# A change to a kernel

A Trainium2 kernel in raw Bass. Each change is traced through the code before it is run; then its result is given, and at the end why.

## The inputs

From the reference program:

~~~python
kernel_name = 'mk_perceiver_d2_seqx_r2_b53e89'
~~~

The reference program's inputs, by name, type and shape:

~~~text
x: float32 [32, 32, 512]
ctx_1024: float32 [32, 257, 512]
L0_attn_w_qkv: float32 [1536, 512]
L0_attn_w_proj: float32 [512, 512]
L0_attn_q_norm_w: float32 [32]
L0_attn_k_norm_w: float32 [32]
L0_ffn_gate_w: float32 [512, 32]
L0_ffn_gate_b: float32 [32]
L0_ffn_w1: float32 [32, 512, 2048]
L0_ffn_b1: float32 [32, 2048]
L0_ffn_w2: float32 [32, 2048, 512]
L0_ffn_b2: float32 [32, 512]
L1_xattn_Wq: float32 [512, 512]
L1_xattn_bq: float32 [512]
L1_xattn_Wk: float32 [512, 512]
L1_xattn_bk: float32 [512]
L1_xattn_Wv: float32 [512, 512]
L1_xattn_bv: float32 [512]
L1_xattn_Wo: float32 [512, 512]
L1_xattn_bo: float32 [512]
L1_attn_norm_g: float32 [512]
L1_attn_norm_b: float32 [512]
L1_attn_qw: float32 [512, 512]
L1_attn_kw: float32 [512, 512]
L1_attn_vw: float32 [512, 512]
L1_attn_ow: float32 [512, 512]
L1_attn_ob: float32 [512]
L1_attn_ffn_norm_g: float32 [512]
L1_attn_ffn_norm_b: float32 [512]
L1_attn_w1: float32 [1024, 512]
L1_attn_b1: float32 [1024]
L1_attn_w2: float32 [512, 1024]
L1_attn_b2: float32 [512]
L1_ffn_w_freq_real: float32 [512, 512]
L1_ffn_w_freq_imag: float32 [512, 512]
L1_ffn_bias: float32 [512]
~~~

## The kernel

This version passes the check below. Parts that the changes do not touch are left out, as marked.

~~~python
import numpy as np
from contextlib import ExitStack
import concourse.bass as bass
from concourse import mybir
B, T, D = 32, 32, 512
# ... lines 6 to 11 stand in the diff
KD = D // P
SC = 86
SJ = 3
SL = S - 2 * SC
E, F = 32, 2048
CAP = 77
# ... lines 18 to 28 left out
class Steps:
    def __init__(self, eng, sem):
        self.eng, self.sem, self.base, self.per, self.i, self.k = eng, sem, 0, 0, None, 0
    def loop(self, i, per, first):
        self.base += self.k - first * per
        self.i, self.per, self.k = i, per, 0
# ... lines 35 to 38 left out
    def step(self, ins):
        ins.then_inc(self.sem, 1)
        self.k += 1
        at = self.base + self.k
        self.eng.wait_ge(self.sem, at if self.i is None else self.i * self.per + at)
def weave(main, side, after):
    left = list(after)
    for n, _ in enumerate(main):
# ... lines 47 to 50 left out
    for _ in side:
        raise AssertionError("a piece is left")
def run(stage):
    for _ in stage:
        pass
def interleave(order, **stages):
    for key in order:
        if key in stages:
            next(stages[key], None)
    for key, stage in stages.items():
        for _ in stage:
            raise AssertionError(f"a piece of {key} is left")
# ... lines 63 to 69 stand in the diff
            return st.enter_context(nc.semaphore(name))
        WORDS = 53160
        arena = st.enter_context(nc.sbuf_tensor("arena", [P, WORDS], fp32))
        ps = st.enter_context(nc.psum_tensor("ps", [P, 8, 512], fp32))
        uidx = st.enter_context(nc.sbuf_tensor("uidx", [P, 2, 2, NT], u32))
        def view(off, *dims):
            n = int(np.prod(dims))
            assert off + n <= WORDS, (off, dims)
            a = arena[:, off:off + n]
            if len(dims) == 2:
                a = a.rearrange("p (a b) -> p a b", a=dims[0])
            if len(dims) == 3:
                a = a.rearrange("p (a b c) -> p a b c", a=dims[0], b=dims[1])
            if len(dims) == 4:
                a = a.rearrange("p (a b c d) -> p a b c d", a=dims[0], b=dims[1], c=dims[2])
            return a
        class Region:
            def __init__(self, off, size):
                self.at, self.end = off, off + size
            def take(self, *dims):
                n = int(np.prod(dims))
                assert self.at + n <= self.end, (dims, self.at + n - self.end)
                self.at += n
                return view(self.at - n, *dims)
        keep = Region(0, WORDS)
        x_sb = keep.take(NT, D)
        xhat = keep.take(NT, D)
        M_sb = keep.take(KD, D)
        id_sb, tri_sb, ones_sb, gones_sb = (keep.take(P) for _ in range(4))
        causal_sb, iotad_sb = keep.take(T), keep.take(E)
        gw_sb, gb_sb = keep.take(KD, E), keep.take(E)
# ... lines 101 to 106 stand in the diff
        RW = KD * F
        ring_off = [[keep.at + (2 * a + b) * RW for b in range(2)] for a in range(2)]
        w1_sb = [view(ring_off[s][0], KD, F) for s in range(2)]
# ... lines 110 to 125 stand in the diff
        ms, rs = rA.take(2 * H), rA.take(2 * H)
        xn0, xnT0, xn1 = rA.take(D), rA.take(KD, P), rA.take(D)
        qT = rA.take(HG, P)
        Kbd = rA.take(NB, HG, P)
        vA = rA.take(D)
        sA, pA, pT = rA.take(H, T), rA.take(H, T), rA.take(H, T)
# ... lines 132 to 137 stand in the diff
        pm1, pm2, rv1, rv2, rv3 = (W.take(NT) for _ in range(5))
        kk, pos, val, gidx, sidx = (W.take(2, NT) for _ in range(5))
        W = Region(work_off, work_size)
        hT = [W.take(FT, CAP) for _ in range(2)]
        xeT = [W.take(KD, CAPP) for _ in range(2)]
# ... lines 143 to 150 stand in the diff
        wqkv1_sb, ow_sb = rC.take(KD, 3 * D), rC.take(KD, D)
        rC = Region(ring_off[1][0], RW)
        fw1_sb, fw2_sb = rC.take(KD, F2), rC.take(FT2, D)
        W = Region(work_off, work_size)
        ctxT_c = W.take(2, KD, SC * SJ)
# ... lines 156 to 162 stand in the diff
        ssq, nrm = W.take(2), W.take(2)
        rC = Region(ring_off[1][1], RW)
# ... lines 165 to 172 left out
        hT2 = qk1.rearrange("p a (f t) -> p (a f) t", t=P)
        qkT1, v1 = rC.take(2, KD, P), rC.take(D)
# ... lines 175 to 183 stand in the diff
        x1_ps, g_rdy, hA_rdy, hTA_ps, hTA_rdy, gated_ps = (sem(n) for n in (
            "x1_ps", "g_rdy", "hA_rdy", "hTA_ps", "hTA_rdy", "gated_ps"))
        qkv_ps, sq_rdy, vA_rdy, ms_rdy, rs_rdy, qkr_rdy = (sem(n) for n in (
            "qkv_ps", "sq_rdy", "vA_rdy", "ms_rdy", "rs_rdy", "qkr_rdy"))
        qkT_ps, qkT_rdy, s_ps, sA_rdy, pA_rdy, PTb_rdy, oTA_ps, oTA_rdy, proj_ps, gate_ps, lg_rdy, bd_zero = (sem(n) for n in (
            "qkT_ps", "qkT_rdy", "s_ps", "sA_rdy", "pA_rdy", "PTb_rdy", "oTA_ps", "oTA_rdy", "proj_ps", "gate_ps", "lg_rdy", "bd_zero"))
        pr_sub, pr_exp, oh_rdy, cnt_ps, idx_rdy, scattered = (sem(n) for n in (
            "pr_sub", "pr_exp", "oh_rdy", "cnt_ps", "idx_rdy", "scattered"))
        w1_in, w2_in, b2_in, xe_in, y_stored = ([sem(f"{n}{s}") for s in range(2)] for n in (
# ... lines 193 to 199 stand in the diff
                             "v_ps", "v_ev", "pt_ps", "pt_ev", "pv_ps", "oT_c"))
        wo_ps, gs_rdy, gst_ps, gv_rdy, grs_rdy = (sem(n) for n in (
            "wo_ps", "gs_rdy", "gst_ps", "gv_rdy", "grs_rdy"))
        qkv1_ps, ssq_rdy, ssc_rdy, nrm_rdy, v1_rdy, q1_rdy, k1_rdy, qkT1_ps, qkT1_rdy, st_ps, PTd_rdy = (
            sem(n) for n in ("qkv1_ps", "ssq_rdy", "ssc_rdy", "nrm_rdy", "v1_rdy", "q1_rdy", "k1_rdy",
                             "qkT1_ps", "qkT1_rdy", "st_ps", "PTd_rdy"))
# ... lines 206 to 213 stand in the diff
        PLAN_A = "agzawwgagzgagzaa"
        PLAN_C = [0, 2, 4, 5, 8, 10, 11, 13, 15, 17, 19, 20, 21, 23, 25, 26, 27, 29]
# ... lines 216 to 221 left out
        def rows(ap):
            return ap.rearrange("(k p) n -> p k n", p=P)
# ... lines 224 to 233 stand in the diff
            with eng.Fori(2, NT - 1) as i:
                if my is not None:
                    my.loop(i, per, 2)
                interleave(PLAN_A, a=scored(i), g=gated(i + 1), z=attended(i - 1), w=routed(i - 2))
# ... lines 238 to 244 stand in the diff
            if keys0 is not None:
                keys0()
            weave(cross(0, True), head(1), PLAN_C[N_TAIL:])
            with eng.Fori(1, NT - 1) as i:
                if my is not None:
                    my.loop(i, per, 1)
                weave(cross(i, True), chain(tail(i - 1), head(i + 1)), PLAN_C)
            if my is not None:
                my.leave(NT - 1)
            weave(cross(NT - 1, False), tail(NT - 2), PLAN_C[:N_TAIL])
            run(tail(NT - 1))
# ... lines 256 to 279 stand in the diff
                                 ctxT[NB * i + b].rearrange("k p s -> p k s")).then_inc(ctxT_in, 16)
            def load_ctx(i):
                for b in range(NB):
                    sp.dma_start(ctx_sb[0:SC, b, 0:2, :],
                                 ctx[NB * i + b, 0:2 * SC, :].rearrange("(j p) d -> p j d", p=SC)
                                 ).then_inc(ctx_in, 16)
# ... lines 286 to 296 stand in the diff
                after(h_ps, NHB * (e - 1))
                sp.dma_start(w1_sb[s], rows(w1[e])).then_inc(w1_in[s], 16)
                after(y_ps, e - 1)
                sp.dma_start(w2_sb[s], rows(w2[e])).then_inc(w2_in[s], 16)
            def load_rows(e, s):
                wait(sp, xeT_ps, e - 1)
                sp.dma_start(xe_sb[s][0:CAP, :], xe_dram[bass.ts(e, CAP), :]).then_inc(xe_in[s], 16)
                wait(sp, y_rdy, e - 1)
                sp.dma_start(b2_sb[s][0:CAP, :],
# ... lines 306 to 338 stand in the diff
                    load_ctxc(NB * i + b, b % 2)
                if more:
                    for b in range(2):
                        sp.wait_ge(v_ps, SJ * (NB * i + (b + 3)))
                        load_ctxc(NB * i + (NB + b), b)
            def store(i):
                sp.wait_ge(out_rdy, i + 1)
# ... lines 346 to 354 left out
            sp.wait_ge(stored, 16 * NT)
        @block.gpsimd
        def _(pool):
            pool.memset(zeros, 0.0).then_inc(zeros_set, 1)
# ... lines 359 to 365 left out
            def gated(i):
# ... lines 367 to 373 left out
            def scored(i):
# ... lines 375 to 381 left out
            def attended(i):
                yield
                yield
                norm_root(2, i)
                yield
# ... lines 387 to 394 stand in the diff
                        out=xe_dram, out_offset=bass.IndirectOffsetOnAxis(ap=uidx[:, 0, k, i:i + 1], axis=0),
                        in_=xhat[:, i, :], in_offset=None, bounds_check=E * CAP - 1, oob_is_err=False
                    ).then_inc(scattered, 16)
            def store_y(e, s):
                pool.wait_ge(y_rdy, e + 1)
                pool.dma_start(y_dram[bass.ts(e, CAP), :], y_sb[s][0:CAP, :]).then_inc(y_stored[s], 16)
# ... lines 401 to 403 left out
            for s in range(2):
                pool.wait_ge(y_stored[s], 16 * (E // 2))
            for i in range(NT):
                for k in range(2):
# ... lines 408 to 414 stand in the diff
                yield
                yield
            def cross(i, more):
                for _ in range(8 * NB):
                    yield
            def tail(i):
# ... lines 421 to 439 left out
        def _(act):
            my = Steps(act, act_step)
            def xT_out(a, n, bank, gain=None, shift=None, dst=xnT):
# ... lines 443 to 447 left out
                for k in range(KD):
                    ins = act.activation(dst[:, k, :], ps[:, bank, k * P:(k + 1) * P], ACT.Identity,
                                         bias=shift[:, k:k + 1], scale=gain[:, k:k + 1])
                    if k == KD - 1:
# ... lines 452 to 463 stand in the diff
                yield
                act.wait_ge(x1_ps, i + 1)
                act.activation(g_sb, ps[:, 1, 0:S], ACT.Gelu_apprx_tanh).then_inc(g_rdy, 1)
# ... lines 467 to 470 left out
                act.activation(hTA[0:SL, 2, :], ps[0:SL, 0, 2 * P:3 * P], ACT.Copy).then_inc(hTA_rdy, 1)
                yield
                yield
            def scored(i):
# ... lines 475 to 482 left out
                act.activation(vA, ps[:, 6, :], ACT.Copy).then_inc(vA_rdy, 1)
# ... lines 484 to 494 left out
            def attended(i):
                act.wait_ge(sA_rdy, i + 1)
                act.activation(pA, sA, ACT.Exp).then_inc(pA_rdy, 1)
                yield
                act.wait_ge(oTA_ps, i + 1)
                act.activation(oTA, ps[:, 7, :].rearrange("p (k t) -> p k t", k=KD), ACT.Copy).then_inc(oTA_rdy, 1)
                yield
                yield
            def routed(i):
                xT_out(2, i, 7)
# ... lines 505 to 513 stand in the diff
                act.activation(xeT[s][:, :, 0:CAP], ps[:, 6 + s, 0:KD * CAP].rearrange("p (k c) -> p k c", k=KD),
                               ACT.Copy).then_inc(xeT_rdy, 1)
            def hidden_out(e, s):
                for g in range(NHB):
                    act.wait_ge(hb_rdy, NHB * e + (g + 1))
# ... lines 519 to 528 left out
            def head(i):
# ... lines 530 to 533 left out
            def keys_out(bb):
                for m in range(KD):
                    act.wait_ge(k_ps, KD * bb + (m + 1))
                    act.activation(kT_c[:, m, :], ps[:, bK(m), 0:S], ACT.Identity,
                                   bias=bk_sb[:, m:m + 1], scale=1.0).then_inc(k_ev, 1)
                    if m == 1:
                        yield
            def cross(i, more):
                for b in range(NB):
                    bb = NB * i + b
                    for g in range(HG):
                        act.wait_ge(nmx_rdy, HG * bb + (g + 1))
                        act.activation(P_c[:, g, :], ps[:, bS(g), 0:S], ACT.Exp, bias=nmx[:, g:g + 1],
                                       scale=SCALE, accum_out=smc[:, g:g + 1]).then_inc(exp_c, 1)
# ... lines 548 to 562 left out
            def tail(i):
# ... lines 564 to 582 left out
                act.activation(oT1, ps[:, 7, :], ACT.Copy).then_inc(oT1_rdy, 1)
# ... lines 584 to 597 left out
                yield
# ... lines 599 to 605 stand in the diff
            TT, TS, STT = dve.tensor_tensor, dve.tensor_scalar, dve.scalar_tensor_tensor
            def bc(ap, *shape):
                return ap.broadcast_to(list(shape))
            def layer_norm(a, src, dst, n, done=None):
# ... lines 610 to 613 left out
                TS(veps, mv[:, 1:2], LN_EPS, None, ALU.add).then_inc(ln_stats[a], 1)
                dve.wait_ge(ln_rstd[a], n + 1)
                ins = TS(dst, src, mv[:, 0:1], rstd, ALU.subtract, ALU.mult)
                if done is None:
# ... lines 618 to 641 stand in the diff
                dve.wait_ge(g_rdy, i + 1)
                TT(hA, g_sb, ps[:, 1, 0:S], ALU.mult).then_inc(hA_rdy, 1)
                yield
                yield
                dve.wait_ge(gated_ps, i + 1)
                TT(xt, xt, ps[:, 2, :], ALU.add)
                layer_norm(1, xt, xn1, i, xn_rdy[1])
# ... lines 649 to 654 stand in the diff
                TS(ms, ms, 1.0 / DH, RMS_EPS, ALU.mult, ALU.add).then_inc(ms_rdy, 1)
# ... lines 656 to 667 left out
                TT(qkr, ropeA, ropeB, ALU.add).then_inc(qkr_rdy, 1)
                yield
                yield
# ... lines 671 to 676 stand in the diff
                my.step(dve.reduce_max(mxA, sA, AX.X))
                TT(sA, sA, bc(mxA.unsqueeze(2), P, H, T), ALU.subtract).then_inc(sA_rdy, 1)
                dve.wait_ge(pA_rdy, i + 1)
                my.step(dve.reduce_sum(sumA, pA, AX.X))
                my.step(dve.reciprocal(rsA, sumA))
                my.step(TT(pA, pA, bc(rsA.unsqueeze(2), P, H, T), ALU.mult))
                my.step(dve.transpose(pT.rearrange("p h t -> p (h t)"), pA.rearrange("p h t -> p (h t)")))
                for b in range(NB):
                    dve.tensor_copy(PTb[q4[b], :, q4[b]], pT[q4[b]]).then_inc(PTb_rdy, 1)
                yield
                yield
                dve.wait_ge(proj_ps, i + 1)
                TT(xt, xt, ps[:, 7, :], ALU.add)
                layer_norm(2, xt, xn, i, xn_rdy[2])
                my.step(TS(tile_of(xhat, i), xt, mv[:, 0:1], rstd, ALU.subtract, ALU.mult))
                yield
            def routed(i):
                yield
# ... lines 695 to 701 stand in the diff
                return bc(v.unsqueeze(2), P, NT, E)
            iota3 = bc(iotad_sb.unsqueeze(1), P, NT, E)
            step(dve.reduce_max(rv1, lg, AX.X))
            TT(t_a, lg, over_e(rv1), ALU.subtract).then_inc(pr_sub, 1)
# ... lines 706 to 709 left out
            for k, (oh, pm) in enumerate(((oh1, pm1), (oh2, pm2))):
# ... lines 711 to 715 left out
                if k == 0:
# ... lines 717 to 722 stand in the diff
            step(TT(wts[:, 1, :], pm2, rv2, ALU.mult))
            step(dve.memset(off_sb[:, 0, :], 0.0))
            for s in range(2):
# ... lines 726 to 735 stand in the diff
            step(TS(val, pos, float(CAP), None, ALU.is_lt))
# ... lines 737 to 741 left out
            step(TT(sidx, gidx, val, ALU.add))
# ... lines 743 to 748 stand in the diff
                    dve.wait_ge(h_ps, NHB * e + (g + 1))
                    fs = slice(g * HB, (g + 1) * HB)
                    TT(hT[s][:, fs, :], ps[:, g, 0:HB * CAPP].rearrange("p (f c) -> p f c", c=CAPP)[:, :, 0:CAP],
                       bc(tile_of(b1_sb, e)[:, fs].unsqueeze(2), P, HB, CAP), ALU.add).then_inc(hb_rdy, 1)
                dve.wait_ge(b2_in[s], 16 * i + 16)
                dve.wait_ge(y_ps, e + 1)
                wait(dve, y_stored[s], 16 * i)
                TT(y_sb[s][0:CAP, :], ps[0:CAP, 4 + s, :], b2_sb[s][0:CAP, :], ALU.add).then_inc(y_rdy, 1)
            for s in range(2):
                expert(s, s, 0)
# ... lines 759 to 772 stand in the diff
                dve.reduce_sum(gs[:, H:2 * H], t1.rearrange("p (g c) -> p g c", g=H), AX.X).then_inc(gs_rdy, 1)
            def group_norm(src, n, bank):
# ... lines 775 to 778 left out
                TS(gvar, gvar, 0.0, GN_EPS, ALU.max, ALU.add).then_inc(gv_rdy, 1)
# ... lines 780 to 782 left out
                TT(xn.rearrange("p (g c) -> p g c", g=H), t1.rearrange("p (g c) -> p g c", g=H),
                   bc(grs.unsqueeze(2), P, H, DH), ALU.mult).then_inc(xn_rdy[1], 1)
            def head(i):
# ... lines 786 to 790 left out
                for q in range(HQ):
                    dve.tensor_copy(Qbd[q4[q], :, :, q4[q]],
                                    qTs[q4[q]].rearrange("p g (b t) -> p b g t", b=NB)).then_inc(Qbd_rdy, 1)
                yield
            def cross(i, more):
                for b in range(NB):
                    bb = NB * i + b
# ... lines 798 to 827 left out
            def tail(i):
# ... lines 829 to 865 left out
                dve.wait_ge(spec_ps, i + 1)
# ... lines 867 to 873 stand in the diff
                for n, (lhsT, rhs) in enumerate(pairs):
                    ins = pe.matmul(dst, lhsT, rhs, start=(n == 0), stop=(n == len(pairs) - 1))
                if last is not None:
                    ins.then_inc(last, 1)
            def chunk(k):
                return slice(k * P, (k + 1) * P)
            def transposes(a, src, n, bank):
                pe.wait_ge(xn_rdy[a], n + 1)
# ... lines 882 to 901 stand in the diff
                yield
# ... lines 903 to 923 left out
                ins.then_inc(gated_ps, 1)
                yield
            def scored(i):
# ... lines 927 to 932 stand in the diff
                    group(ps[:, 4 + a, :], [(xnT[:, k, :], wqkv0_sb[:, k, a * D:(a + 1) * D]) for k in range(KD)],
# ... lines 934 to 952 left out
            def attended(i):
                yield
                pe.wait_ge(PTb_rdy, NB * i + NB)
                pe.wait_ge(vA_rdy, i + 1)
                wait(pe, lg_rdy, i)
                for g in range(HG):
                    for q in range(HQ):
                        h = HQ * g + q
                        ins = pe.matmul(ps[q4[q], 7, chunk(g)], vA[:, h * DH:(h + 1) * DH], PTb[:, h, :],
                                        start=True, stop=True)
                ins.then_inc(oTA_ps, 1)
                yield
                pe.wait_ge(oTA_rdy, i + 1)
# ... lines 966 to 981 stand in the diff
                    ins = pe.transpose(ps[:, 6 + s, k * CAP:(k + 1) * CAP], xe_sb[s][0:CAP, chunk(k)],
# ... lines 983 to 992 left out
            def result(e, s, i):
                pe.wait_ge(w2_in[s], 16 * i + 16)
                wait(pe, y_rdy, e - 1)
                for f in range(FT):
                    if f % HB == 0:
                        pe.wait_ge(hT_rdy, NHB * e + (f // HB + 1))
                    ins = pe.matmul(ps[0:CAP, 4 + s, :], hT[s][:, f, :], w2_sb[s][:, f, :],
                                    start=(f == 0), stop=(f == FT - 1))
                ins.then_inc(y_ps, 1)
# ... lines 1002 to 1010 left out
            pair(0)
# ... lines 1012 to 1018 stand in the diff
                yield
# ... lines 1020 to 1024 left out
            def keys(i, b, before):
                bb = NB * i + b
                pe.wait_ge(ctxc_in[b % 2], 32 * i + 16 * (b // 2 + 1))
                for m in range(KD):
                    if before is not None:
                        pe.wait_ge((v_ev, v_ev, pt_ev, pt_ev)[m], SJ * before + (2, 3, 1, 2)[m])
                    group(ps[:, bK(m), 0:S],
                          [(WkT_sb[:, k, chunk(m)], ctxT_c[:, b % 2, k, 0:S]) for k in range(KD)], k_ps)
                    if m == 1:
                        yield
            def cross(i, more):
                pe.wait_ge(Qbd_rdy, HQ * i + HQ)
                for b in range(NB):
                    bb = NB * i + b
# ... lines 1039 to 1079 left out
            def tail(i):
# ... lines 1081 to 1101 left out
                for a in range(2):
                    if a:
                        pe.wait_ge(PTd_rdy, 2 * NB * i + NB)
# ... lines 1105 to 1110 left out
                pe.wait_ge(PTd_rdy, 2 * NB * i + 2 * NB)
# ... lines 1112 to 1121 left out
                group_sums(2 * i + 1, 6)
                yield
# ... lines 1124 to 1129 stand in the diff
                          f1_ps if f == FT2 - 1 else None)
# ... lines 1131 to 1135 left out
                yield
# ... lines 1137 to 1150 stand in the diff
    c["ones"] = np.ones((P, P), np.float32)
    c["gones"] = ((p[:, None] // T == p[None, :] // T) / float(T * D // H)).astype(np.float32)
    t = np.arange(T)
    c["causal"] = np.tile(np.where(t[None, :] <= t[:, None], 0.0, -1e30).astype(np.float32), (NB, 1))
    c["iotad"] = np.tile((E - np.arange(E)).astype(np.float32), (P, 1))
    freqs = (np.float32(32.0) ** (-np.arange(0, DH, 2, dtype=np.float32) / DH)).astype(np.float32)
    rot = (t.astype(np.float32)[:, None] * freqs[None, :]).astype(np.float32)
    cos, sin = np.cos(rot).astype(np.float32), np.sin(rot).astype(np.float32)
    c["cosT"] = np.tile(np.concatenate([cos, cos], 1), (NB, 1))
    c["sinS"] = np.tile(np.concatenate([-sin, sin], 1), (NB, 1))
# ... lines 1161 to 1166 left out
    c["decay"] = np.tile(dec, (NB, 1, 1))
# ... lines 1168 to 1170 left out
def kernel(**inputs):
# ... lines 1172 to 1175 left out
    qkw = np.stack([a["L0_attn_q_norm_w"], a["L0_attn_k_norm_w"]])
# ... lines 1177 to 1198 left out
    for name, v in laid.items():
        v = np.ascontiguousarray(v)
        arrays[f"in_{name}"] = v
        aps[name] = nc.dram_tensor(f"in_{name}", v.shape, mybir.dt.from_np(v.dtype), kind="ExternalInput").ap()
    aps["out"] = nc.dram_tensor("out_0", (B * T, D), fp32, kind="ExternalOutput").ap()
    aps["xe_dram"] = nc.dram_tensor("xe_rows", (E * CAP, D), fp32).ap()
    aps["y_dram"] = nc.dram_tensor("y_rows", (E * CAP, D), fp32).ap()
# ... lines 1206 to 1208 left out
~~~

## The check

Each version is built for the chip and then run in the instruction-level simulator with its race detector on. The run must end, and the outputs must be finite and agree with the reference within bounds. A version can fail by a data race, a semaphore race, a deadlock, NaN or inf, wrong values, a read of memory that it has not written, or a refusal by the build. The simulator fills memory that was never written with NaN and refuses most reads of bytes that still belong to an earlier tile.

## Change 1, to the kernel above

~~~diff
--- before.py
+++ after.py
@@ -6,6 +6,7 @@
 S = 257
 P = 128
 NT = B * T // P
+HD = D // 2 + 1
 NB = P // T
 H, DH = 16, 32
 HG, HQ = 4, 4
@@ -63,7 +64,7 @@
 def perceiver_kernel(nc, x, ctx, ctxT, wqkv0T, wproj0T, qkw, qkw_sw, cosT, sinS, gate_w, gate_b,
                      w1, b1, w2, b2, WqT, bq, WkT, bk, WvT, bv, WoT, bo,
                      gng, gnb, wqkv1T, owT, ob, fng, fnb, fw1T, fb1, fw2T, fb2,
-                     Wr, Wi, fbias, dftC, dftS, dftN, ident, tri, ones, gones, causal,
+                     Wr, Wi, fbias, dftC, dftS, ident, tri, ones, gones, causal,
                      decay, iotad, out, xe_dram, y_dram):
     with ExitStack() as st:
         def sem(name):
@@ -101,6 +102,7 @@
         lg = keep.take(NT, E)
         wts = keep.take(2, NT)
         b1_sb = keep.take(E, FT)
+        bq_sb, bk_sb = keep.take(KD), keep.take(KD)
         mv, stats, rstd, veps = keep.take(2), keep.take(6), keep.take(1), keep.take(1)
         half_sb = keep.take(2 * H)
         xn, xnT = keep.take(D), keep.take(KD, P)
@@ -110,16 +112,16 @@
         w2_sb = [view(ring_off[s][1], FT, D) for s in range(2)]
         work_off = keep.at + 4 * RW
         work_size = WORDS - work_off
-        rM = Region(ring_off[0][0], 2 * RW)
-        C_sb, S_sb, N_sb, Wr_sb, Wi_sb, ATr, ATi = (rM.take(KD, D) for _ in range(7))
         rA = Region(ring_off[1][0], RW)
         wqkv0_sb, wproj0_sb = rA.take(KD, 3 * D), rA.take(KD, D)
         rA = Region(ring_off[1][1], RW)
         ctx_sb = rA.take(NB, SJ, D)
+        rA.take(2 * DH)
         CW, SW = rA.take(2, DH), rA.take(2, DH)
         cos_sb, sin_sb, qkw_sb, qkws_sb = rA.take(DH), rA.take(DH), rA.take(2, DH), rA.take(2, DH)
         W = Region(work_off, work_size)
-        ctxT_sb = W.take(NB, KD, SC * SJ)
+        ctxT_sb = W.take(NB, KD, S)
+        zeros = W.take(4, D)
         rA = Region(ring_off[0][0], 2 * RW)
         g_sb, hA, hTA = rA.take(S), rA.take(S), rA.take(SJ, P)
         qkn, ropeA, ropeB, qkr, sq = (rA.take(2 * H, DH) for _ in range(5))
@@ -132,6 +134,11 @@
         mxA, sumA, rsA = rA.take(H), rA.take(H), rA.take(H)
         PTb = rA.take(H, P)
         oTA = rA.take(KD, P)
+        rM = Region(ring_off[1][1], RW)
+        Wr_sb, Wi_sb = rM.take(KD, D), rM.take(KD, D)
+        C_sb, S_sb = rM.take(KD, HD), rM.take(KD, HD)
+        rM = Region(ring_off[1][0], RW)
+        ATr, ATi, tmpM = rM.take(KD, D), rM.take(KD, D), rM.take(2, HD)
         W = Region(work_off, work_size)
         prob, t_a, t_b, oh1, oh2, cnt = (W.take(NT, E) for _ in range(6))
         off_sb = W.take(NT, E)
@@ -143,8 +150,7 @@
         y_sb = [W.take(D) for _ in range(2)]
         b2_sb = [W.take(D) for _ in range(2)]
         xe_sb = [W.take(D) for _ in range(2)]
-        zeros = view(ring_off[1][0], 4, D)
-        yg = view(ring_off[1][1], 2 * NT, D)
+        yg = view(ring_off[1][0], 2 * NT, D)
         rC = Region(ring_off[0][0], RW)
         WkT_sb, WvT_sb, WqT_sb, WoT_sb = (rC.take(KD, D) for _ in range(4))
         rC = Region(ring_off[0][1], RW)
@@ -156,7 +162,7 @@
         PTd = W.take(H, P)
         bv_sb, bo_sb, ob_sb, fb2_sb, fbias_sb = (W.take(D) for _ in range(5))
         decay_sb = W.take(H, T)
-        bq_sb, bk_sb, gng_sb, gnb_sb, fng_sb, fnb_sb = (W.take(KD) for _ in range(6))
+        gng_sb, gnb_sb, fng_sb, fnb_sb = (W.take(KD) for _ in range(4))
         fb1_sb = W.take(FT2)
         gs, gvar = W.take(2 * H), W.take(H)
         gm, g2, grs = (W.take(H) for _ in range(3))
@@ -175,9 +181,11 @@
         oT1 = v1
         consts_in, x_in, dft_in, wA_in, wC_in, b1_in = (sem(n) for n in (
             "consts_in", "x_in", "dft_in", "wA_in", "wC_in", "b1_in"))
+        x0_in, id_in = sem("x0_in"), sem("id_in")
         pads_zero, zeros_set, xe_zeroed, half_set = (sem(n) for n in ("pads_zero", "zeros_set", "xe_zeroed", "half_set"))
         dve_step, act_step = sem("dve_step"), sem("act_step")
-        at_ps, at_sb, m_ps, m_sb = sem("at_ps"), sem("at_sb"), sem("m_ps"), sem("m_sb")
+        at_ps, at_tmp, at_sb, m_ps, m_tmp, m_sb = (sem(n) for n in (
+            "at_ps", "at_tmp", "at_sb", "m_ps", "m_tmp", "m_sb"))
         ln_stats, ln_rstd, xn_rdy, xT_ps, xT_rdy = ([sem(f"{n}{a}") for a in range(3)] for n in (
             "ln_stats", "ln_rstd", "xn_rdy", "xT_ps", "xT_rdy"))
         ctxT_in, ctx_in = sem("ctxT_in"), sem("ctx_in")
@@ -193,7 +201,7 @@
             "w1_in", "w2_in", "b2_in", "xe_in", "y_stored"))
         xeT_ps, xeT_rdy, h_ps, hb_rdy, hT_rdy, y_ps, y_rdy = (sem(n) for n in (
             "xeT_ps", "xeT_rdy", "h_ps", "hb_rdy", "hT_rdy", "y_ps", "y_rdy"))
-        gathered, moe_added = sem("gathered"), sem("moe_added")
+        gathered, gathered0, moe_added, wK_in, wF_in = (sem(n) for n in ("gathered", "gathered0", "moe_added", "wK_in", "wF_in"))
         ctxc_in = [sem(f"ctxc_in{s}") for s in range(2)]
         q_ps, Qbd_rdy, k_ps, k_ev, sc_ps, nmx_rdy, exp_c, pn_rdy, v_ps, v_ev, pt_ps, pt_ev, pv_ps, oT_c = (
             sem(n) for n in ("q_ps", "Qbd_rdy", "k_ps", "k_ev", "sc_ps", "nmx_rdy", "exp_c", "pn_rdy",
@@ -206,8 +214,8 @@
         oT1_ps, oT1_rdy, ow_ps, f1_ps, f1_rdy, f2_ps, spec_ps, out_rdy, stored = (sem(n) for n in (
             "oT1_ps", "oT1_rdy", "ow_ps", "f1_ps", "f1_rdy", "f2_ps", "spec_ps", "out_rdy", "stored"))
         SCALE = DH ** -0.5
-        N_CONST = 8
-        WA, WC = 6, 20
+        N_CONST = 7
+        WA, WK, WC, WF = 6, 3, 16, 2
         q4 = [slice(32 * q, 32 * q + 32) for q in range(4)]
         HB = 4
         NHB = FT // HB
@@ -224,10 +232,13 @@
         def wait(eng, s, value):
             if not (isinstance(value, int) and value <= 0):
                 eng.wait_ge(s, value)
+        def first_at(eng, i, tile, s, value):
+            if isinstance(i, int) and i == tile:
+                eng.wait_ge(s, value)
         def chain(*stages):
             for stage in stages:
                 yield from stage
-        def phase_a(eng, gated, scored, attended, routed, my, per):
+        def phase_a(eng, gated, scored, attended, routed, spectral, my, per):
             run(gated(0))
             interleave(PLAN_A, a=scored(0), g=gated(1))
             interleave(PLAN_A, a=scored(1), g=gated(2), z=attended(0))
@@ -238,7 +249,7 @@
             if my is not None:
                 my.leave(NT - 1)
             interleave(PLAN_A, a=scored(NT - 1), z=attended(NT - 2), w=routed(NT - 3))
-            interleave(PLAN_A, z=attended(NT - 1), w=routed(NT - 2))
+            interleave("zwwmzzm", z=attended(NT - 1), w=routed(NT - 2), m=spectral)
             run(routed(NT - 1))
         def phase_c(eng, head, cross, tail, my, per, keys0=None):
             run(head(0))
@@ -256,24 +267,8 @@
         block = st.enter_context(nc.Block())
         @block.sync
         def _(sp):
-            for dst, src in ((C_sb, dftC), (Wr_sb, Wr), (S_sb, dftS), (Wi_sb, Wi), (N_sb, dftN)):
-                sp.dma_start(dst, rows(src)).then_inc(dft_in, 16)
-            for dst, src in ((id_sb, ident), (tri_sb, tri), (ones_sb, ones), (gones_sb, gones),
-                             (causal_sb, causal), (iotad_sb, iotad), (gw_sb, rows(gate_w)),
-                             (gb_sb, gate_b.partition_broadcast(P))):
-                sp.dma_start(dst, src).then_inc(consts_in, 16)
-            sp.dma_start(x_sb, x.rearrange("(i p) d -> p i d", p=P)).then_inc(x_in, 16)
-            sp.wait_ge(zeros_set, 1)
-            for e in range(0, E, 4):
-                sp.dma_start(xe_dram[e * CAP:(e + 4) * CAP, :].rearrange("(e c) d -> c e d", c=CAP),
-                             zeros[0:CAP, :, :]).then_inc(xe_zeroed, 16)
-            sp.wait_ge(xe_zeroed, 16 * (E // 4))
-            sp.dma_start(wqkv0_sb, rows(wqkv0T)).then_inc(wA_in, 16)
-            sp.dma_start(wproj0_sb, rows(wproj0T)).then_inc(wA_in, 16)
-            for dst, src in ((cos_sb, cosT), (sin_sb, sinS), (qkw_sb, qkw.partition_broadcast(P)),
-                             (qkws_sb, qkw_sw.partition_broadcast(P))):
-                sp.dma_start(dst, src).then_inc(wA_in, 16)
-            sp.dma_start(b1_sb, b1).then_inc(b1_in, 16)
+            sp.dma_start(x_sb[:, 0, :], x[0:P, :]).then_inc(x0_in, 16)
+            sp.dma_start(id_sb, ident).then_inc(id_in, 16)
             def load_ctxT(i):
                 for b in range(NB):
                     sp.dma_start(ctxT_sb[:, b, :, 0:S],
@@ -286,11 +281,27 @@
                     sp.dma_start(ctx_sb[0:SL, b, 2, :], ctx[NB * i + b, 2 * SC:S, :]).then_inc(ctx_in, 16)
             load_ctxT(0)
             load_ctx(0)
+            for dst, src in ((wqkv0_sb, rows(wqkv0T)), (cos_sb, cosT), (sin_sb, sinS),
+                             (qkw_sb, qkw.partition_broadcast(P)), (qkws_sb, qkw_sw.partition_broadcast(P)),
+                             (wproj0_sb, rows(wproj0T))):
+                sp.dma_start(dst, src).then_inc(wA_in, 16)
+            sp.dma_start(x_sb[:, 1:NT, :], x[P:, :].rearrange("(i p) d -> p i d", p=P)).then_inc(x_in, 16)
+            for dst, src in ((causal_sb, causal), (gw_sb, rows(gate_w)), (gb_sb, gate_b.partition_broadcast(P)),
+                             (tri_sb, tri), (ones_sb, ones), (gones_sb, gones), (iotad_sb, iotad)):
+                sp.dma_start(dst, src).then_inc(consts_in, 16)
+            sp.dma_start(b1_sb, b1).then_inc(b1_in, 16)
+            sp.wait_ge(zeros_set, 1)
+            for e in range(0, E, 4):
+                sp.dma_start(xe_dram[e * CAP:(e + 4) * CAP, :].rearrange("(e c) d -> c e d", c=CAP),
+                             zeros[0:CAP, :, :]).then_inc(xe_zeroed, 16)
             with sp.Fori(1, NT) as i:
                 sp.wait_ge(x1_ps, i)
                 load_ctxT(i)
                 sp.wait_ge(gated_ps, i)
                 load_ctx(i)
+            sp.wait_ge(gated_ps, NT)
+            for dst, src in ((Wr_sb, Wr), (C_sb, dftC), (Wi_sb, Wi), (S_sb, dftS)):
+                sp.dma_start(dst, rows(src)).then_inc(dft_in, 16)
             def load_expert(e, s, i):
                 def after(sm, value):
                     wait(sp, sm, value)
@@ -306,33 +317,36 @@
                              b2[bass.ts(e, 1), :].rearrange("a d -> (a d)").partition_broadcast(CAP)
                              ).then_inc(b2_in[s], 16)
             sp.wait_ge(gate_ps, NT)
-            for s in range(2):
-                load_expert(s, s, 0)
+            load_expert(0, 0, 0)
             sp.wait_ge(scattered, 16 * 2 * NT)
             for s in range(2):
                 load_rows(s, s)
+            sp.wait_ge(m_sb, 2 * KD)
+            load_expert(1, 1, 0)
             with sp.Fori(1, E // 2) as i:
                 for s in range(2):
                     load_expert(2 * i + s, s, i)
                     load_rows(2 * i + s, s)
-            sp.wait_ge(h_ps, NHB * E)
-            sp.wait_ge(y_ps, E)
+            def load_c(sm, *pairs):
+                for dst, src in pairs:
+                    sp.dma_start(dst, src).then_inc(sm, 16)
+            sp.wait_ge(h_ps, NHB * (E - 1))
+            load_c(wK_in, (WkT_sb, rows(WkT)), (bk_sb, bk), (bq_sb, bq))
+            load_c(wC_in, (WvT_sb, rows(WvT)), (WqT_sb, rows(WqT)), (WoT_sb, rows(WoT)))
+            sp.wait_ge(y_ps, E - 1)
+            load_c(wC_in, (wqkv1_sb, rows(wqkv1T)), (ow_sb, rows(owT)))
+            def load_ctxc(bb, s):
+                sp.dma_start(ctxT_c[:, s, :, 0:S], ctxT[bb].rearrange("k p s -> p k s")).then_inc(ctxc_in[s], 16)
+            load_ctxc(0, 0)
             for s in range(2):
                 sp.wait_ge(y_stored[s], 16 * (E // 2))
-            for dst, src in ((WkT_sb, rows(WkT)), (WvT_sb, rows(WvT)), (WqT_sb, rows(WqT)),
-                             (bq_sb, bq), (bk_sb, bk), (bv_sb, bv.partition_broadcast(P)),
-                             (WoT_sb, rows(WoT)), (bo_sb, bo.partition_broadcast(P)),
-                             (wqkv1_sb, rows(wqkv1T)), (gng_sb, gng), (gnb_sb, gnb),
-                             (decay_sb, decay), (ow_sb, rows(owT)), (ob_sb, ob.partition_broadcast(P)),
-                             (fng_sb, fng), (fnb_sb, fnb), (fb1_sb, fb1),
-                             (fw1_sb, rows(fw1T)), (fw2_sb, rows(fw2T)),
-                             (fb2_sb, fb2.partition_broadcast(P)),
-                             (fbias_sb, fbias.partition_broadcast(P))):
-                sp.dma_start(dst, src).then_inc(wC_in, 16)
-            def load_ctxc(bb, s):
-                sp.dma_start(ctxT_c[:, s, :, 0:S], ctxT[bb].rearrange("k p s -> p k s")).then_inc(ctxc_in[s], 16)
-            for s in range(2):
-                load_ctxc(s, s)
+            load_ctxc(1, 1)
+            load_c(wC_in, (bv_sb, bv.partition_broadcast(P)), (bo_sb, bo.partition_broadcast(P)),
+                   (gng_sb, gng), (gnb_sb, gnb), (decay_sb, decay), (ob_sb, ob.partition_broadcast(P)),
+                   (fng_sb, fng), (fnb_sb, fnb), (fb1_sb, fb1), (fb2_sb, fb2.partition_broadcast(P)),
+                   (fbias_sb, fbias.partition_broadcast(P)))
+            sp.wait_ge(moe_added, 2 * NT)
+            load_c(wF_in, (fw1_sb, rows(fw1T)), (fw2_sb, rows(fw2T)))
             def tile_c(i, more):
                 for b in range(2, NB):
                     sp.wait_ge(v_ps, SJ * (NB * i + (b - 1)))
@@ -387,8 +401,9 @@
             def routed(i):
                 yield
                 yield
-            phase_a(pool, gated, scored, attended, routed, None, None)
+            phase_a(pool, gated, scored, attended, routed, iter(()), None, None)
             pool.wait_ge(idx_rdy, 2)
+            pool.wait_ge(xe_zeroed, 16 * (E // 4))
             for i in range(NT):
                 for k in range(2):
                     pool.indirect_dma_start(
@@ -408,7 +423,7 @@
                     pool.indirect_dma_start(
                         out=yg[:, 2 * i + k, :], out_offset=None, in_=y_dram,
                         in_offset=bass.IndirectOffsetOnAxis(ap=uidx[:, 1, k, i:i + 1], axis=0)
-                    ).then_inc(gathered, 16)
+                    ).then_inc(gathered if i else gathered0, 16)
             def head(i):
                 norm_root(0, NT + i)
                 yield
@@ -452,12 +467,18 @@
                         ins.then_inc(xT_rdy[a], 1)
                     else:
                         my.step(ins)
-            for m in range(KD):
-                act.wait_ge(at_ps, m + 1)
-                act.activation(ATr[:, m, :], ps[:, m, :], ACT.Copy).then_inc(at_sb, 1)
-            for m in range(KD):
-                act.wait_ge(m_ps, m + 1)
-                act.activation(M_sb[:, m, :], ps[:, m, :], ACT.Copy, scale=1.0 / D).then_inc(m_sb, 1)
+            def spectral_chunk(m):
+                for half in range(2):
+                    n = 2 * m + half
+                    act.wait_ge(at_ps, n + 1)
+                    if n >= 2:
+                        act.wait_ge(at_sb, 2 * (n - 1))
+                    act.activation(tmpM[:, half, :], ps[:, 2 * half + 1, 0:HD], ACT.Copy).then_inc(at_tmp, 1)
+            def spectral():
+                spectral_chunk(0)
+                yield
+                spectral_chunk(1)
+                yield
             def gated(i):
                 yield
                 xT_out(0, i, 0, dst=xnT0)
@@ -505,9 +526,19 @@
                 yield
                 yield
             act.wait_ge(bd_zero, 1)
-            phase_a(act, gated, scored, attended, routed, None, None)
+            phase_a(act, gated, scored, attended, routed, spectral(), None, None)
             act.wait_ge(pr_sub, 1)
             act.activation(prob, t_a, ACT.Exp).then_inc(pr_exp, 1)
+            spectral_chunk(2)
+            spectral_chunk(3)
+            for m in range(KD):
+                act.wait_ge(m_ps, m + 1)
+                if m == 0:
+                    act.wait_ge(at_sb, 4 * KD)
+                if m >= 2:
+                    act.wait_ge(m_sb, 2 * (m - 1))
+                act.activation(tmpM[:, m % 2, :], ps[:, 2 * (m % 2) + 1, 0:HD], ACT.Copy, scale=1.0 / D
+                               ).then_inc(m_tmp, 1)
             act.wait_ge(pads_zero, 1)
             def rows_out(e, s):
                 act.wait_ge(xeT_ps, e + 1)
@@ -599,7 +630,11 @@
                 xT_out(1, 3 * i + (NT + 2), 5)
                 yield
                 yield
-            phase_c(act, head, cross, tail, my, 13, lambda: run(keys_out(0)))
+            act.wait_ge(wK_in, 16 * WK)
+            act.wait_ge(y_ps, E)
+            run(keys_out(0))
+            act.wait_ge(wC_in, 16 * WC)
+            phase_c(act, head, cross, tail, my, 13)
         @block.vector
         def _(dve):
             my = Steps(dve, dve_step)
@@ -618,24 +653,15 @@
                     my.step(ins)
                 else:
                     ins.then_inc(done, 1)
-            for m in range(KD):
-                dve.wait_ge(at_ps, KD + m + 1)
-                dve.tensor_copy(ATi[:, m, :], ps[:, 4 + m, :]).then_inc(at_sb, 1)
-            dve.wait_ge(wA_in, 16 * WA)
-            cs, sn = (bc(a.unsqueeze(1), P, 2, DH) for a in (cos_sb, sin_sb))
-            my.step(TT(CW, qkw_sb, cs, ALU.mult))
-            my.step(TT(SW, qkws_sb, sn, ALU.mult))
-            dve.wait_ge(m_ps, KD)
             my.step(dve.memset(PTb, 0.0))
             dve.memset(Kbd, 0.0).then_inc(bd_zero, 1)
-            dve.wait_ge(consts_in, 16 * N_CONST)
-            dve.wait_ge(x_in, 16)
             def tile_of(a, i):
                 if isinstance(i, int):
                     return a[:, i, :]
                 return a[:, bass.ds(i, 1), :].rearrange("p a d -> p (a d)")
             def gated(i):
                 xt = tile_of(x_sb, i)
+                first_at(dve, i, 1, x_in, 16)
                 layer_norm(0, xt, xn0, i, xn_rdy[0])
                 yield
                 yield
@@ -649,6 +675,11 @@
                 yield
             def scored(i):
                 yield
+                first_at(dve, i, 0, wA_in, 16 * WA)
+                if isinstance(i, int) and i == 0:
+                    cs, sn = (bc(a.unsqueeze(1), P, 2, DH) for a in (cos_sb, sin_sb))
+                    my.step(TT(CW, qkw_sb, cs, ALU.mult))
+                    my.step(TT(SW, qkws_sb, sn, ALU.mult))
                 yield
                 dve.wait_ge(sq_rdy, i + 1)
                 my.step(dve.reduce_sum(ms, sq, AX.X))
@@ -671,6 +702,7 @@
                 yield
             def attended(i):
                 xt = tile_of(x_sb, i)
+                first_at(dve, i, 0, consts_in, 16 * N_CONST)
                 dve.wait_ge(s_ps, i + 1)
                 my.step(STT(sA, ps[:, 6, :].rearrange("p (h t) -> p h t", h=H), SCALE,
                             bc(causal_sb.unsqueeze(1), P, H, T), ALU.mult, ALU.add))
@@ -695,7 +727,25 @@
                 dve.wait_ge(gate_ps, i + 1)
                 TT(tile_of(lg, i), ps[:, 7, 0:E], gb_sb, ALU.add).then_inc(lg_rdy, 1)
                 yield
-            phase_a(dve, gated, scored, attended, routed, my, 15)
+            def mirrored(dst, plain, other, done):
+                scale = 1.0 if done is at_sb else 1.0 / D
+                STT(dst[:, 0:HD], plain[:, 0:HD], scale, other[:, 0:HD], ALU.mult, ALU.add).then_inc(done, 1)
+                STT(dst[:, HD:D], plain[:, HD - 2:0:-1], scale, other[:, HD - 2:0:-1],
+                    ALU.mult, ALU.subtract).then_inc(done, 1)
+            def spectral_chunk(m):
+                dve.wait_ge(at_tmp, 2 * m + 1)
+                mirrored(ATr[:, m, :], ps[:, 0, :], tmpM[:, 0, :], at_sb)
+                dve.wait_ge(at_tmp, 2 * m + 2)
+                STT(ATi[:, m, 0:HD], tmpM[:, 1, :], -1.0, ps[:, 2, 0:HD], ALU.mult, ALU.add).then_inc(at_sb, 1)
+                STT(ATi[:, m, HD:D], tmpM[:, 1, HD - 2:0:-1], -1.0, ps[:, 2, HD - 2:0:-1],
+                    ALU.mult, ALU.subtract).then_inc(at_sb, 1)
+            def spectral():
+                spectral_chunk(0)
+                yield
+                spectral_chunk(1)
+                yield
+            dve.wait_ge(x0_in, 16)
+            phase_a(dve, gated, scored, attended, routed, spectral(), my, 15)
             dve.wait_ge(lg_rdy, NT)
             step = my.step
             def over_e(v):
@@ -717,6 +767,7 @@
                     step(TS(t_b, oh, -4.0, None, ALU.mult))
                     step(TT(prob, prob, t_b, ALU.add))
             TT(t_a, oh1, oh2, ALU.add).then_inc(oh_rdy, 1)
+            spectral_chunk(2)
             step(TT(rv1, pm1, pm2, ALU.add))
             step(dve.reciprocal(rv2, rv1))
             step(TT(wts[:, 0, :], pm1, rv2, ALU.mult))
@@ -726,10 +777,10 @@
                 ins = dve.memset(xeT[s], 0.0)
             ins.then_inc(pads_zero, 1)
             dve.wait_ge(cnt_ps, 2)
-            tot = ps[:, 1, 0:NT * E].rearrange("p (i e) -> p i e", e=E)
+            tot = ps[:, 5, 0:NT * E].rearrange("p (i e) -> p i e", e=E)
             for i in range(1, NT):
                 step(TT(off_sb[:, i, :], off_sb[:, i - 1, :], tot[:, i - 1, :], ALU.add))
-            step(TT(cnt, off_sb, ps[:, 0, 0:NT * E].rearrange("p (i e) -> p i e", e=E), ALU.add))
+            step(TT(cnt, off_sb, ps[:, 4, 0:NT * E].rearrange("p (i e) -> p i e", e=E), ALU.add))
             for k, oh in enumerate((oh1, oh2)):
                 step(TT(t_b, oh, cnt, ALU.mult))
                 step(dve.reduce_sum(pos[:, k, :], t_b, AX.X))
@@ -743,6 +794,10 @@
             dve.tensor_copy(uidx[:, 0, :, :], sidx).then_inc(idx_rdy, 1)
             dve.tensor_copy(uidx[:, 1, :, :], gidx).then_inc(idx_rdy, 1)
             dve.wait_ge(idx_rdy, 2)
+            spectral_chunk(3)
+            for m in range(KD):
+                dve.wait_ge(m_tmp, m + 1)
+                mirrored(M_sb[:, m, :], ps[:, 2 * (m % 2), :], tmpM[:, m % 2, :], m_sb)
             dve.wait_ge(b1_in, 16)
             def expert(e, s, i):
                 for g in range(NHB):
@@ -759,14 +814,19 @@
             with dve.Fori(1, E // 2) as i:
                 for s in range(2):
                     expert(2 * i + s, s, i)
-            dve.wait_ge(gathered, 16 * 2 * NT)
-            for i in range(NT):
-                for k in range(2):
-                    step(STT(x_sb[:, i, :], yg[:, 2 * i + k, :], wts[:, k, i:i + 1], x_sb[:, i, :],
-                             ALU.mult, ALU.add))
+            dve.wait_ge(y_ps, E)
+            for s in range(2):
+                dve.wait_ge(y_stored[s], 16 * (E // 2))
             step(dve.memset(PTd, 0.0))
             step(dve.memset(Qbd, 0.0))
-            dve.wait_ge(wC_in, 16 * 21)
+            def add_experts(i):
+                for k in range(2):
+                    ins = STT(x_sb[:, i, :], yg[:, 2 * i + k, :], wts[:, k, i:i + 1], x_sb[:, i, :],
+                              ALU.mult, ALU.add)
+                    ins.then_inc(moe_added, 1)
+                    dve.wait_ge(moe_added, 2 * i + k + 1)
+            dve.wait_ge(gathered0, 32)
+            add_experts(0)
             def group_sums(src):
                 step(TT(t1, src, src, ALU.mult))
                 step(dve.reduce_sum(gs[:, 0:H], src.rearrange("p (g c) -> p g c", g=H), AX.X))
@@ -867,7 +927,13 @@
                 step(TT(t1, ps[:, 6, :], fbias_sb, ALU.add))
                 TT(xt, xt, t1, ALU.add).then_inc(out_rdy, 1)
                 yield
-            phase_c(dve, head, cross, tail, my, 43)
+            def other_tiles():
+                dve.wait_ge(gathered, 32 * (NT - 1))
+                for i in range(1, NT):
+                    add_experts(i)
+                dve.wait_ge(wC_in, 16 * WC)
+            dve.wait_ge(wK_in, 16 * WK)
+            phase_c(dve, head, cross, tail, my, 43, other_tiles)
         @block.tensor
         def _(pe):
             def group(dst, pairs, last=None):
@@ -882,20 +948,22 @@
                 for k in range(KD):
                     ins = pe.transpose(ps[:, bank, chunk(k)], src[:, chunk(k)], id_sb)
                 ins.then_inc(xT_ps[a], 1)
-            pe.wait_ge(dft_in, 16 * 5)
-            for m in range(KD):
-                group(ps[:, m, :], [(a[:, k, chunk(m)], f[:, k, :]) for a, f in ((Wr_sb, C_sb), (Wi_sb, S_sb))
-                                    for k in range(KD)], at_ps)
-            for m in range(KD):
-                group(ps[:, 4 + m, :], [(a[:, k, chunk(m)], f[:, k, :]) for a, f in ((Wr_sb, S_sb), (Wi_sb, N_sb))
-                                        for k in range(KD)], at_ps)
-            pe.wait_ge(at_sb, 2 * KD)
-            for m in range(KD):
-                group(ps[:, m, :], [(a[:, k, chunk(m)], f[:, k, :]) for a, f in ((ATr, C_sb), (ATi, S_sb))
-                                    for k in range(KD)], m_ps)
-            pe.wait_ge(m_sb, KD)
-            pe.wait_ge(consts_in, 16 * N_CONST)
-            pe.wait_ge(wA_in, 16 * WA)
+            def product(bank, pairs, last=None):
+                group(ps[:, bank, 0:HD], [(a[:, k, cs], f[:, k, :]) for a, cs, f in pairs for k in range(KD)], last)
+            def spectral_chunk(m):
+                for half, (f0, f1) in enumerate(((C_sb, S_sb), (S_sb, C_sb))):
+                    n = 2 * m + half
+                    if n >= 2:
+                        pe.wait_ge(at_sb, 2 * (n - 1))
+                    product(2 * half, [(Wr_sb, chunk(m), f0)])
+                    product(2 * half + 1, [(Wi_sb, chunk(m), f1)], at_ps)
+            def spectral():
+                pe.wait_ge(dft_in, 16 * 4)
+                spectral_chunk(0)
+                yield
+                spectral_chunk(1)
+                yield
+            pe.wait_ge(id_in, 16)
             def gated(i):
                 yield
                 transposes(0, xn0, i, 0)
@@ -927,6 +995,7 @@
                 transposes(1, xn1, i, 3)
                 yield
                 pe.wait_ge(xT_rdy[1], i + 1)
+                first_at(pe, i, 0, wA_in, 16 * WA)
                 for a in range(3):
                     if a == 2:
                         wait(pe, sA_rdy, i)
@@ -966,16 +1035,26 @@
                 group(ps[:, 7, :], [(oTA[:, k, :], wproj0_sb[:, k, :]) for k in range(KD)], proj_ps)
                 yield
             def routed(i):
+                first_at(pe, i, 0, consts_in, 16 * N_CONST)
                 transposes(2, xn, i, 7)
                 yield
                 pe.wait_ge(xT_rdy[2], i + 1)
                 group(ps[:, 7, 0:E], [(xnT[:, k, :], gw_sb[:, k, :]) for k in range(KD)], gate_ps)
                 yield
-            phase_a(pe, gated, scored, attended, routed, None, None)
+            phase_a(pe, gated, scored, attended, routed, spectral(), None, None)
+            spectral_chunk(2)
             pe.wait_ge(oh_rdy, 1)
             ohs = t_a.rearrange("p i e -> p (i e)")
             for n, m in enumerate((tri_sb, ones_sb)):
-                pe.matmul(ps[:, n, 0:NT * E], m, ohs, start=True, stop=True).then_inc(cnt_ps, 1)
+                pe.matmul(ps[:, 4 + n, 0:NT * E], m, ohs, start=True, stop=True).then_inc(cnt_ps, 1)
+            spectral_chunk(3)
+            pe.wait_ge(at_sb, 4 * KD)
+            for m in range(KD):
+                if m >= 2:
+                    pe.wait_ge(m_sb, 2 * (m - 1))
+                product(2 * (m % 2), [(ATr, chunk(m), C_sb)])
+                product(2 * (m % 2) + 1, [(ATi, chunk(m), S_sb)], m_ps)
+            pe.wait_ge(m_sb, 2 * KD)
             def rows_in(e, s, i):
                 pe.wait_ge(xe_in[s], 16 * i + 16)
                 for k in range(KD):
@@ -1012,7 +1091,6 @@
             with pe.Fori(1, E // 2 - 1) as i:
                 pair(i)
             pair(E // 2 - 1, True)
-            pe.wait_ge(wC_in, 16 * 21)
             def head(i):
                 yield
                 transposes(0, xn, NT + i, 5)
@@ -1124,6 +1202,7 @@
                 transposes(1, xn, 3 * i + (NT + 1), 7)
                 yield
                 pe.wait_ge(xT_rdy[1], 3 * i + (NT + 2))
+                pe.wait_ge(wF_in, 16 * WF)
                 for f in range(FT2):
                     group(ps[:, 5 + f // 4, chunk(f % 4)],
                           [(fw1_sb[:, k, chunk(f)], xnT[:, k, :]) for k in range(KD)],
@@ -1137,14 +1216,16 @@
                 pe.wait_ge(xT_rdy[1], 3 * i + (NT + 3))
                 group(ps[:, 6, :], [(xnT[:, k, :], M_sb[:, k, :]) for k in range(KD)], spec_ps)
                 yield
-            phase_c(pe, head, cross, tail, None, None, lambda: run(keys(0, 0, None)))
+            pe.wait_ge(wK_in, 16 * WK)
+            run(keys(0, 0, None))
+            pe.wait_ge(wC_in, 16 * WC)
+            phase_c(pe, head, cross, tail, None, None)
 def constants():
     c = {}
     n = np.arange(D)
     ang = 2.0 * np.pi * ((n[:, None] * n[None, :]) % D) / D
-    c["dftC"] = np.cos(ang).astype(np.float32)
-    c["dftS"] = np.sin(ang).astype(np.float32)
-    c["dftN"] = -c["dftC"]
+    c["dftC"] = np.cos(ang).astype(np.float32)[:, 0:HD]
+    c["dftS"] = np.sin(ang).astype(np.float32)[:, 0:HD]
     c["ident"] = np.eye(P, dtype=np.float32)
     p = np.arange(P)
     c["tri"] = (p[:, None] < p[None, :]).astype(np.float32)
~~~

### Trace

1. Hunks in order.
- `HD` = 257; `dftN` argument goes.
- `bq_sb`, `bk_sb` move to `keep`. `rM` moves to ring[1][1] (Wr, Wi, C, S) and ring[1][0] (ATr, ATi, tmpM). `zeros` goes to W; `yg` to ring[1][0]; a 64-word pad precedes CW.
- New semaphores `x0_in, id_in, at_tmp, m_tmp, gathered0, wK_in, wF_in`. Counts become 7 and 6/3/16/2.
- `phase_a` gains a spectral stage, with last plan "zwwmzzm".
- SP: loads reordered, DFT loaded late, phase C loads split.
- Pool: waits `xe_zeroed`; first gather pair counted on `gathered0`.
- Act, DVE, PE: half-spectrum product in PSUM banks 0–3, counts in banks 4/5, expert sums split, keys before `head(0)`.

2. Space. `keep` = 4096+4096+2048+512+64+128+32+256+16+512+8+10+32+512+512 = 12834 words. RW = 8192, so `work_off` = 45602 and `work_size` = 7558. Phase A W is 4112+2048 = 6160. rM is 4096+2056 = 6152 and 4096+514 = 4610. Printed phase C W is about 7300. All fit.

3. Does the DFT load destroy CW or `ctx_sb`? `ctx_sb` spans 0..6144, the pad ends at 6208, and S_sb ends at 6152, below CW. The load follows `sp.wait_ge(gated_ps, NT)`, after the last read of `ctx_sb`. Closed.

4. Do ATr, ATi and tmpM destroy `wqkv0_sb` (0..6144 of ring[1][0])? They are first written after `at_ps`, incremented by a PE matmul that follows `scored(7)`. The Trainium skill's TensorE page states that matmuls complete in program order. `wproj0_sb`, still needed by `attended(7)`, starts at 6144, above 4610. Closed.

5. Startup waits. `x0_in` covers tile 0; `first_at(dve, i, 1, x_in, 16)` runs in the unrolled `gated(1)`. The 7 constants are causal, gw, gb, tri, ones, gones and iotad, awaited in DVE `attended(0)`, before their first printed uses. `id_in` guards the transposes. wA has six loads: DVE waits before CW/SW, PE before the first `wqkv0_sb` group. CW/SW steps occur only at integer i = 0, so the loop's 15 steps are unchanged.

6. Zeros. W 4112..6160 may lie over the expert-phase `b2_sb` and `xe_sb`. Their loads follow `scattered`, and pool scatters only after `xe_zeroed` reaches 128. That also orders the DRAM zeroing before the scatter. Closed.

7. Spectral banks. Before bank 0 is overwritten, PE has waited on the hTA evacuation within gated; bank 1 has `hA_rdy`; bank 2 is read before layer norm 1 makes `xn_rdy[1]`, awaited in `scored(7)`; for the transposes of `xn1` in bank 3 there is `xT_rdy[1]`. `attended` and `routed` use banks 6/7 in printed lines. Hidden scored lines cannot be checked.

8. Chunk handshake. n=0: PE fills banks 0 and 1, Act copies bank 1 to tmpM[0], DVE reads bank 0 with tmpM[0] and adds 2 to `at_sb`. n=1 uses banks 2/3. n=2 waits `at_sb` 2 on both PE and Act, n=3 waits 4, n=7 waits 12. Each reuse waits for the DVE reads of n-2. Total 16 = `4 * KD`, awaited by PE and by Act at m = 0. In the M loop m=2 waits `m_sb` 2 and m=3 waits 4; the final count 8 matches `2 * KD`. No two engines share a bank without a wait.

9. Does the plan deadlock? z, w and m are advanced 3, 2 and 2 times, matching their yields. PE: routed(6), chunk 0, softmax product, projection, chunk 1, routed(7). DVE: softmax, logits(6), chunk 0, projection add, chunk 1. Chunk 1 on PE needs only `at_sb` 2 and 4 from chunk 0. Afterwards PE does chunk 2, counts, chunk 3; Act does exp, chunks 2 and 3; DVE does one-hots, chunk 2, counts, indices, chunk 3. `oh_rdy` precedes DVE chunk 2 and `cnt_ps` precedes PE chunk 3, so no cycle forms.

10. Values. For n > 256 cosine mirrors and sine changes sign. ATr's mirror is plain − other, as `ALU.subtract` gives. ATi = WrS − WiC; its mirror −WiC − WrS matches (tmp·−1) − PSUM. `HD - 2:0:-1` gives 255..1, 255 elements for 257..511. M scales both terms by 1/D: Act scales one, STT the other. Each STT has one PSUM input, which the Trainium skill's PSUM page permits. Whether the builder accepts a negative slice is not settled by printed code; the skill's VectorE page does name step ±1 as an access form.

11. Expert loads. Expert 0 touches ring[0] after `gate_ps` 8, where only finished phase A scratch lives. Expert 1 touches ring[1] after `m_sb` 8, past every read of C, S, ATr and tmpM. `load_rows` beforehand needs only `scattered`, which needs indices from DVE, not expert 1. The counts in banks 4/5 are read before hidden work of expert 0, so `result(0)` cannot overwrite them early.

12. Phase C loads. `h_ps` at 31·NHB ends use of `w1_sb[0]`, so ring[0][0] is free. `y_ps` 31 means experts 0..30 ended: `w2_sb[0]` and hT[0] are free. `ctxT_c` slot 0 spans 0..1032, inside hT[0]'s 1232. Slot 1 reaches hT[1], but waits for both `y_stored` at 256. wC counts 3+2+11 = 16. The biases in W also follow `y_stored`.

13. Gathers. yg fills ring[1][0] after all stores, so `w1_sb[1]` is dead. `gathered0` reaches 32 and `gathered` 224 = 32·7. `fw1`/`fw2` overwrite yg only after `moe_added` 16. DVE reaches that after `head(0)`, which needs wC but not wF; PE waits wF only in the tail. No cycle. PTd's memset follows `y_ps` 32 and all stores.

14. Can early `keys(0, 0, None)` overwrite a y bank being read? Expert 30's bank 4 is read by DVE before expert 31's `hb_rdy`, which precedes `hT_rdy` and hence `result(31)`. Expert 31's bank 5 may still be read when keys starts. The `bK` definition is left out, but bank 5 receives head transposes and bands 5–7 the tail, woven beside cross, so `bK` there looks unlikely though not proved. Correction to wording: "bands" means banks. Act's `y_ps, E` wait covers a `kT_c` lying over `w2_sb[1]`.

15. Weighing. No printed line shows a fault. The riskiest new accesses are the DFT and AT buffers laid over live phase A buffers, closed by `sp.wait_ge(gated_ps, NT)` and `at_ps`. Left over are the unseen `bK` against bank 5 and the reversed slices. The forecast is a pass.

Verdict before the run: it passes the check (chance of passing: 77 in 100).

### Result

The version passed the check.

## Why change 1 passed

A near version failed with a semaphore race:

~~~text
SemaphoreRace: DVE (I-1974) waits for semaphore $184 gathered >= 32, which can be met by Pool (I-471) (incremented it to 16), Pool (I-474) (incremented it to 32) and also by Pool (I-513) (incremented it to 240), Pool (I-516) (incremented it to 256): on hardware the wait may pass after either.
~~~

From that version to this one:

~~~diff
--- before.py
+++ after.py
@@ -202,5 +202,5 @@
         xeT_ps, xeT_rdy, h_ps, hb_rdy, hT_rdy, y_ps, y_rdy = (sem(n) for n in (
             "xeT_ps", "xeT_rdy", "h_ps", "hb_rdy", "hT_rdy", "y_ps", "y_rdy"))
-        gathered, moe_added, wK_in, wF_in = (sem(n) for n in ("gathered", "moe_added", "wK_in", "wF_in"))
+        gathered, gathered0, moe_added, wK_in, wF_in = (sem(n) for n in ("gathered", "gathered0", "moe_added", "wK_in", "wF_in"))
         ctxc_in = [sem(f"ctxc_in{s}") for s in range(2)]
         q_ps, Qbd_rdy, k_ps, k_ev, sc_ps, nmx_rdy, exp_c, pn_rdy, v_ps, v_ev, pt_ps, pt_ev, pv_ps, oT_c = (
@@ -424,5 +424,5 @@
                         out=yg[:, 2 * i + k, :], out_offset=None, in_=y_dram,
                         in_offset=bass.IndirectOffsetOnAxis(ap=uidx[:, 1, k, i:i + 1], axis=0)
-                    ).then_inc(gathered, 16)
+                    ).then_inc(gathered if i else gathered0, 16)
             def head(i):
                 norm_root(0, NT + i)
@@ -826,5 +826,5 @@
                     ins.then_inc(moe_added, 1)
                     dve.wait_ge(moe_added, 2 * i + k + 1)
-            dve.wait_ge(gathered, 32)
+            dve.wait_ge(gathered0, 32)
             add_experts(0)
             def group_sums(src):
@@ -929,5 +929,5 @@
                 yield
             def other_tiles():
-                dve.wait_ge(gathered, 32 * NT)
+                dve.wait_ge(gathered, 32 * (NT - 1))
                 for i in range(1, NT):
                     add_experts(i)
~~~

The easiest place to break is the split of the expert sum. DVE now calls `add_experts(0)` while the gathers for the other tiles may still be in flight. Sixteen indirect DMAs fill `yg`, each adding 16.

In the near version all sixteen counted on `gathered`, and DVE waited for 32 of a final 256. The message says that this 32 can be met by Pool I-471 and I-474, and also by I-513 and I-516, which raised the count to 240 and 256. By that count these are the first two and the last two gathers. Thirty-two therefore does not show that the two rows of tile 0 have landed.

`.then_inc(gathered if i else gathered0, 16)` gives tile 0 its own semaphore. `dve.wait_ge(gathered0, 32)` is then its complete total. The other fourteen gathers total 224, which `dve.wait_ge(gathered, 32 * (NT - 1))` awaits in full.

The deciding rule is in the message and in the Trainium skill's DMA page: DMAs in flight on one semaphore can fill each other's count, and the page advises one semaphore per in-flight slot. On a chip, the near version could likely add rows that had not landed (not run).

The trace in hindsight. The forecast was right. Step 13 comes closest to the deciding point: "`gathered0` reaches 32 and `gathered` 224 = 32·7" recounts correctly as 2·16 and 14·16. It does not ask why a partial wait on a single semaphore would be unsafe here, and step 15 names the DFT and AT buffers laid over phase A buffers as the riskiest access instead. Steps 7 and 14 rest partly on left-out lines, and step 14's view of `bK` is a guess. The result settles the reversed slices of step 10 for the build and simulator. It also shows that the checker finds no conflict between the early keys and expert 31's bank 5, without showing where `bK` lies.

To carry over. When a wait for a batch of in-flight DMAs is split so that early data can be used sooner, check that each wait asks for the full total of its own semaphore, or that every increment it does not count is ordered after the wait or after the increments it counts, because otherwise later DMAs on a shared one can meet a partial count.
